# A change to a kernel

A Trainium2 kernel in raw Bass. Each change is traced through the code before it is run; then its result is given, and at the end why.

## The inputs

The reference program's inputs, by name, type and shape:

~~~text
dense_ctx: float32 [512, 16]
ids: int32 [512, 50]
tbl_0: float32 [1250, 300]
tbl_1: float32 [12500, 300]
tbl_2: float32 [1250, 300]
tbl_3: float32 [1250, 300]
tbl_4: float32 [1000, 300]
tbl_5: float32 [1000, 300]
tbl_6: float32 [1250, 300]
tbl_7: float32 [12500, 300]
tbl_8: float32 [12500, 300]
tbl_9: float32 [1250, 300]
tbl_10: float32 [1000, 300]
tbl_11: float32 [1250, 300]
tbl_12: float32 [12500, 300]
tbl_13: float32 [1000, 300]
tbl_14: float32 [1250, 300]
tbl_15: float32 [1250, 300]
tbl_16: float32 [1250, 300]
tbl_17: float32 [1250, 300]
tbl_18: float32 [1250, 300]
tbl_19: float32 [12500, 300]
tbl_20: float32 [1000, 300]
tbl_21: float32 [1000, 300]
tbl_22: float32 [1250, 300]
tbl_23: float32 [1250, 300]
tbl_24: float32 [1000, 300]
tbl_25: float32 [1000, 300]
tbl_26: float32 [1250, 300]
tbl_27: float32 [12500, 300]
tbl_28: float32 [1250, 300]
tbl_29: float32 [1000, 300]
tbl_30: float32 [1000, 300]
tbl_31: float32 [1000, 300]
tbl_32: float32 [1000, 300]
tbl_33: float32 [1000, 300]
tbl_34: float32 [1250, 300]
tbl_35: float32 [1000, 300]
tbl_36: float32 [1000, 300]
tbl_37: float32 [1250, 300]
tbl_38: float32 [1000, 300]
tbl_39: float32 [1250, 300]
tbl_40: float32 [1000, 300]
tbl_41: float32 [1000, 300]
tbl_42: float32 [1000, 300]
tbl_43: float32 [1250, 300]
tbl_44: float32 [1250, 300]
tbl_45: float32 [1250, 300]
tbl_46: float32 [1000, 300]
tbl_47: float32 [1000, 300]
tbl_48: float32 [1000, 300]
tbl_49: float32 [1000, 300]
r_label_embedding: float32 [512, 200, 300]
W_top1: float32 [216, 512]
b_top1: float32 [512]
W_top2: float32 [512, 256]
b_top2: float32 [256]
W_top3: float32 [256, 1]
L0_rec_w1: float32 [300, 8]
L0_rec_b1: float32 [8]
L0_rec_w2: float32 [8, 1]
L0_rec_w3: float32 [300, 8]
L0_rec_b3: float32 [8]
L0_rec_w4: float32 [8, 1]
L0_rec_w5: float32 [600, 300]
L0_rec_b5: float32 [300]
L0_rec_w6: float32 [300, 300]
L0_rec_b6: float32 [300]
L0_rec_w7: float32 [44850, 300]
L0_rec_b7: float32 [300]
L0_rec_w8: float32 [600, 300]
L0_rec_b8: float32 [300]
L0_rec_v: float32 [300, 4]
~~~

## The kernel

This version passes the check below. Parts that the changes do not touch are left out, as marked.

~~~python
from contextlib import ExitStack
import numpy as np
import concourse.bass as bass
from concourse import mybir
F32 = mybir.dt.float32
I32 = mybir.dt.int32
ALU = mybir.AluOpType
ACT = mybir.ActivationFunctionType
AX = mybir.AxisListType
P = 128
B, F, E, K = 512, 50, 300, 200
T = 8
C = 4
BT = B // P
EC, ECH = 3, E // 3
CTX, H1, H2 = 16, 512, 256
KZ = K // 2
PAD = float(np.float32(-2 ** 32 + 1))
PAIRS = E * (E - 1) // 2
DG, TP = 5, 125
MIX = 2 * TP
MR = (E - MIX) // 2
TR = 2 + 2 * DG
# ... lines 24 to 35 stand in the diff
NB = FP // GN
GROUPS = B // GB
SLOTS = 60
BATCHES = SLOTS // GN
EW = E + 2
STS = 2
# ... lines 42 to 55 stand in the diff
    row = np.stack([MIX + MR * n + p // DG if n < 2 else TP * (n - 2) + p for n, _ in blocks])
    shift = np.stack([p % DG if n < 2 else 0 * p + a for n, a in blocks])
    step = DG * (1 + np.arange(ROUNDS))[:, None, None]
    i, j, n = (row + shift) + 0 * step, row + step, row + 0 * step
# ... lines 60 to 115 stand in the diff
            return ctx.enter_context(nc.sbuf_tensor(name, shape, dt))
        def pb(name, shape):
# ... lines 118 to 131 stand in the diff
        spare = sb("spare", [P, LK * E])
        w12 = flat0[0:T, 0:2 * P].rearrange("p (a n) -> p a n", a=2)
        wsw = flat0[0:T, 2 * P:2 * P + 2 * (E + 1)].rearrange("p (a n) -> p a n", a=2)
        at = 2 * P + 2 * (E + 1)
        w6T = flat0[0:ECH, at:at + EC * E].rearrange("p (c e) -> p c e", c=EC)
        b6 = flat0[0:ECH, at + EC * E:at + EC * E + EC]
        vi, vj = (flat1[:, n * ROUNDS * TR * C:(n + 1) * ROUNDS * TR * C].rearrange("p (n c) -> p n c", c=C)
                  for n in range(2))
        wt1 = flat0[0:KZ, 0:2 * H1].rearrange("p (c n) -> p c n", c=2)
        wt2 = flat0[:, 2 * H1:2 * H1 + 4 * H2].rearrange("p (c n) -> p c n", c=4)
        at = 2 * H1 + 4 * H2
        wt1c, ctxT = flat0[0:CTX, at:at + H1], flat0[0:CTX, at + H1:at + H1 + B]
        w8 = sb("w8", [ECH, 2 * EC, E])
        hT = sb("hT", [ECH, EC, B])
# ... lines 146 to 154 left out
        wsc = sb("wsc", [P, 2, E + 1])
# ... lines 156 to 166 left out
        rden = sb("rden", [P, 2])
        q_sb = sb("q_sb", [P, E])
        qT = sb("qT", [ECH, EC, 2, P])
        f7s = sb("f7s", [P, E])
# ... lines 171 to 179 stand in the diff
        acc = pb("acc", [P, BT, 512])
        xp = pb("xp", [P, 4, 512])
        o8p = xp[:, 3, 0:E]
        ajunk = o8p
        s_ids = sem("ids_loaded")
        s_pre = sem("score_weights_loaded")
        s_v = sem("v_loaded")
        s_wa = sem("early_weights_loaded")
# ... lines 188 to 198 stand in the diff
        s_side = sem("side_ready")
        s_idx = sem("table_rows_ready")
# ... lines 201 to 218 left out
        s_h = sem("hT_ready")
        s_fo = sem("folded_weights_summed")
# ... lines 221 to 227 stand in the diff
        s_o8 = sem("o8_summed")
        s_o8t = sem("o8_taken")
# ... lines 230 to 235 left out
        s_h1 = sem("h1_ready")
        s_m2 = sem("h2_summed")
# ... lines 238 to 248 stand in the diff
            if n < 6:
                return sflat[:, n * size:(n + 1) * size]
            if n == 6:
                return early[:, 0:size]
            if n == 7:
                return spare[:, :]
            if n < 10:
                return rflat[:, (n - 8) * size:(n - 7) * size]
            return flat1[:, 0:size]
        def batch(j, b):
            q = NB * j + b
# ... lines 260 to 273 stand in the diff
        def _(sp):
            sp.dma_start(ids[:, :], a["ids"]).then_inc(s_ids, 16)
# ... lines 276 to 279 left out
            sp.dma_start(w5, a["w5"].rearrange("(c p) e -> p c e", p=ECH)).then_inc(s_wa, 16)
            sp.dma_start(w6T, a["w6T"].rearrange("(c p) e -> p c e", p=ECH)).then_inc(s_wa, 16)
            sp.dma_start(b6, a["b6"]).then_inc(s_wa, 16)
            sp.dma_start(b5[:, :], a["b5"]).then_inc(s_wa, 16)
# ... lines 284 to 335 stand in the diff
                if before is not None:
                    sp.wait_ge(s_lu, before + 1)
# ... lines 338 to 391 stand in the diff
            sp.wait_ge(s_out, 16)
        @engines.gpsimd
        def _(pool):
# ... lines 395 to 408 left out
            for c in range(CHUNKS):
# ... lines 410 to 413 left out
                pool.wait_ge(s_lab[n], 16 * turn)
# ... lines 415 to 417 left out
                ins.then_inc(s_lp, 1)
        @engines.vector
        def _(dve):
# ... lines 421 to 437 left out
            def score(j, n):
                _, s, count = batch(j, n // GN)
                if n % GN == 0:
                    dve.wait_ge(s_gat[s], count)
                for a2 in range(2):
                    m = 2 * (FP * j + n) + a2
                    if m >= 2:
                        dve.wait_ge(s_sco, m - 1)
                    dve.scalar_tensor_tensor(junk[:, a2, :], stream[:, slot(j, n), 0:E], 1.0, wsc[:, a2, 0:E],
                                             ALU.mult, ALU.mult, accum_out=sa[:, j % 2, a2, n:n + 1]).then_inc(s_sco, 1)
            def maximum(j):
# ... lines 449 to 457 left out
                dve.tensor_scalar(swap[0:GB, :], nm[GB:P, :], -1.0, None, ALU.mult).then_inc(s_ms, 1)
                dve.tensor_scalar(swap[GB:P, :], nm[0:GB, :], -1.0, None, ALU.mult).then_inc(s_ms, 1)
# ... lines 460 to 462 left out
                dve.scalar_tensor_tensor(nmax[:, :], nm[:, :], -1.0, swap[:, :], ALU.mult, ALU.min).then_inc(s_mx, 1)
            def weights(j, b):
                q = NB * j + b
                if b == 0:
                    dve.wait_ge(s_pr, j + 1)
                if q >= STS:
                    dve.wait_ge(s_ws, q - STS + 1)
                shape = [P, GN, 2, GB]
                right = pr[:, j % 2, :, b * GN:(b + 1) * GN].rearrange("p s m -> p m s").unsqueeze(3).broadcast_to(shape)
                left = mask[:, :].unsqueeze(1).unsqueeze(1).broadcast_to(shape)
                dve.tensor_tensor(st[:, q % STS, :, :, :], left, right, ALU.mult).then_inc(s_st, 1)
# ... lines 474 to 503 stand in the diff
                    if j and b == 0:
                        maximum(j - 1)
                    if j and b == 1:
                        weights(j - 1, 0)
                    if j and b in (2, 3):
                        weights(j - 1, 2 * b - 3)
# ... lines 510 to 530 stand in the diff
                    dve.wait_ge(s_lp, LC * (t - 1))
                if t:
                    dve.wait_ge(s_lu, LC * t)
                dve.tensor_copy(o8[:, t % 2, :], acc[:, t, 0:E]).then_inc(s_o8t, 1)
                dve.tensor_copy(o8p, acc[:, t, 0:E]).then_inc(s_o8t, 1)
# ... lines 536 to 538 left out
            def label_chunk(c):
                t = c // LC
                if c % LC == 0:
                    take_o8(t)
                n, turn = label_slot(c)
                dve.wait_ge(s_lab[n], 16 * turn)
                for k in range(LK - pool_rows(c)):
                    sl = labels(c)[:, k * E:(k + 1) * E]
# ... lines 547 to 559 stand in the diff
            def abs_sums(j, b):
                _, s, count = batch(j, b)
                act.wait_ge(s_gat[s], count)
                for n in range(GN * b, GN * (b + 1)):
# ... lines 564 to 568 left out
            def exponentials(j):
# ... lines 570 to 572 left out
                ins.then_inc(s_e1, 1)
            def softmax(j):
                act.wait_ge(s_mx, j + 1)
                if j >= 2:
                    act.wait_ge(s_st, NB * (j - 1))
                for s in range(2):
                    ins = act.activation(pr[:, j % 2, s, :], es[:, j % 2, s, :], ACT.Exp, bias=nmax[:, s:s + 1])
                ins.then_inc(s_pr, 1)
            def take_q(j):
                act.wait_ge(s_rd, j + 1)
                if j:
                    act.wait_ge(s_qx, j)
                act.activation(q_sb[:, :], xp[:, j % 2, 0:E], ACT.Copy, scale=rden[:, j % 2:j % 2 + 1]).then_inc(s_q, 1)
            def take_qT(j):
                act.wait_ge(s_qx, j + 1)
                if j % 2 == 0 and j:
# ... lines 589 to 632 stand in the diff
                act.wait_ge(s_f7x, t + 1)
                if t:
                    act.wait_ge(s_o8, t)
                act.activation(f7T[:, :, :], chunks(xp[0:ECH, 2, 0:EC * P]), ACT.Copy).then_inc(s_f7T, 1)
            def label_sums(c):
                t = c // LC
                if t >= 2 and c % LC == 0:
                    act.wait_ge(s_zx, 2 * (t - 1))
                act.wait_ge(s_lp, c + 1)
                for k in range(LK - pool_rows(c), LK):
                    sl = labels(c)[:, k * E:(k + 1) * E]
                    at = c % LC * LK + k
                    ins = act.activation(sl, sl, ACT.Copy, accum_out=z[:, t % 2, at:at + 1])
                ins.then_inc(s_la, 1)
            def take_z(t, c):
                act.wait_ge(s_zx, 2 * t + c + 1)
                if t:
                    act.wait_ge(s_m1, t)
                act.activation(zT[:, c, :], xp[0:KZ, 0, c * P:(c + 1) * P], ACT.Copy).then_inc(s_zT, 1)
            def take_h1(t):
                act.wait_ge(s_m1, t + 1)
                if t:
                    act.wait_ge(s_m2, t)
                for m in range(4):
                    ins = act.activation(h1T[:, m, :], xp[:, 1, m * P:(m + 1) * P], ACT.Relu, bias=bt1[:, m:m + 1])
                ins.then_inc(s_h1, 1)
            def take_h2(t):
                act.wait_ge(s_m2, t + 1)
                if t:
                    act.wait_ge(s_m3, t)
                for m in range(2):
                    ins = act.activation(h2T[:, m, :], xp[:, 2, m * P:(m + 1) * P], ACT.Relu, bias=bt2[:, m:m + 1])
                ins.then_inc(s_h2, 1)
# ... lines 666 to 710 stand in the diff
            for n in range(2):
                ins = pe.matmul(acc[:, n, 0:E + 1], w12[:, n, :], wsw[:, n, :], start=True, stop=True)
            ins.then_inc(s_wsp, 1)
# ... lines 714 to 722 left out
            ins.then_inc(s_fo, 1)
# ... lines 724 to 727 left out
            def sum_batch(j, b):
# ... lines 729 to 736 left out
                ins.then_inc(s_ws, 1)
            def transpose_q(j):
                pe.wait_ge(s_q, j + 1)
                if j % 2 == 0 and j:
                    pe.wait_ge(s_h, j // 2)
                if j % 2:
                    pe.wait_ge(s_qT, j)
                for c in range(EC):
                    ins = pe.transpose(xp[0:ECH, 2, c * P:(c + 1) * P], q_sb[:, c * ECH:(c + 1) * ECH], ident[:, :])
                ins.then_inc(s_qx, 1)
            def h_products(t):
                pe.wait_ge(s_qT, 2 * t + 2)
                for m in range(EC):
                    for n in range(2 * EC):
# ... lines 751 to 776 stand in the diff
                pe.wait_ge(s_f7s, t + 1)
                for c in range(EC):
                    ins = pe.transpose(xp[0:ECH, 2, c * P:(c + 1) * P], f7s[:, c * ECH:(c + 1) * ECH], ident[:, :])
                ins.then_inc(s_f7x, 1)
            def chain_products(t):
                pe.matmul(acc[:, t, 0:E], ones[:, :], brow[:, 1, :], start=True, stop=False, skip_group_check=True)
                for c in range(EC):
                    pe.matmul(acc[:, t, 0:E], hT[:, c, t * P:(t + 1) * P], w8[:, c, :], start=False, stop=False,
                              skip_group_check=True)
                pe.wait_ge(s_f7T, t + 1)
                for c in range(EC):
                    ins = pe.matmul(acc[:, t, 0:E], f7T[:, c, :], w8[:, EC + c, :], start=False, stop=c == EC - 1,
                                    skip_group_check=True)
                ins.then_inc(s_o8, 1)
            def tower(t, step):
                if step in (0, 2):
                    c = step // 2
                    pe.wait_ge(s_lu, LC * t + (c + 1) * LC // 2)
                    pe.wait_ge(s_la, LC * t + (c + 1) * LC // 2)
# ... lines 796 to 799 left out
                if step == 0:
                    if t == 0:
                        pe.wait_ge(s_top, 16 * TOPS)
# ... lines 803 to 808 left out
                if step in (1, 3):
# ... lines 810 to 815 left out
                    if c == 1:
                        ins.then_inc(s_m1, 1)
                if step == 4:
# ... lines 819 to 821 left out
                    for m in range(2):
                        for c in range(4):
                            ins = pe.matmul(xp[:, 2, m * P:(m + 1) * P], wt2[:, c, m * P:(m + 1) * P], h1T[:, c, :],
                                            start=c == 0, stop=c == 3)
                    ins.then_inc(s_m2, 1)
                if step == 5:
                    pe.wait_ge(s_h2, t + 1)
                    if t:
                        pe.wait_ge(s_y, t)
# ... lines 831 to 863 stand in the diff
    lo, hi = np.minimum(i, j), np.maximum(i, j)
    grid = np.full((ROUNDS, TR, P), PAIRS)
    grid[:, :, 0:TP] = np.where(there, lo * (2 * E - 1 - lo) // 2 + hi - lo - 1, PAIRS)
    w7 = np.concatenate([f["L0_rec_w7"], np.zeros((1, E), np.float32)])
# ... lines 868 to 878 left out
        at = np.full((ROUNDS, TR, P), E)
# ... lines 880 to 908 left out
~~~

## The check

Each version is built for the chip and then run in the instruction-level simulator with its race detector on. The run must end, and the outputs must be finite and agree with the reference within bounds. A version can fail by a data race, a semaphore race, a deadlock, NaN or inf, wrong values, a read of memory that it has not written, or a refusal by the build. The simulator fills memory that was never written with NaN and refuses most reads of bytes that still belong to an earlier tile.

## Change 1, to the kernel above

~~~diff
--- before.py
+++ after.py
@@ -24,12 +24,25 @@
 ROUNDS = E // 2 // DG
 HD = E + E // 2
 REP = HD - MIX + 1
+ROWS = HD + REP * DG
 assert MR * DG == TP and ROUNDS * DG * 2 == E
-HB = B // 2
-TILES = ROUNDS * TR - 1
+HALVES = 2 * ROUNDS
+JOIN, ALONE = 32, 38
+VISITS = ([(u, 0, 1) for u in range(JOIN)] + [(u, 0, 2) for u in range(JOIN, HALVES)] + [(u, 1, 3) for u in range(JOIN)]
+          + [(u, 2, 3) for u in range(JOIN, ALONE)] + [(u, 2, 4) for u in range(ALONE, HALVES)]
+          + [(u, 3, 4) for u in range(ALONE)])
 TH = TR // 2
 RAWS = 4
 CR = 8
+WIDE = 3 * P
+def visit_tiles(u):
+    return TH - (u == HALVES - 1)
+TILES = [(v, k) for v, (u, _, _) in enumerate(VISITS) for k in range(visit_tiles(u))]
+ENDS = np.cumsum([visit_tiles(u) for u, _, _ in VISITS]).tolist()
+BEGUN = np.concatenate([[0], np.cumsum([VISITS[v][2] - VISITS[v][1] for v, _ in TILES])])
+DONE = [max(x for x, (v, _) in enumerate(TILES) if VISITS[v][1] <= t < VISITS[v][2]) for t in range(BT)]
+def later(x, n):
+    return int(np.searchsorted(BEGUN, BEGUN[min(x, len(TILES))] + n))
 GB = 64
 FP = F // 2
 GN = 5
@@ -42,14 +55,15 @@
 LK = 10
 LC = K // LK
 CHUNKS = BT * LC
-HALF = CHUNKS // 2
 SBUFS, TBUFS = 8, 11
+MORE = 56
 BIG = (1, 7, 8, 12, 19, 27)
 ORDER = BIG + tuple(f for f in range(F) if f not in BIG)
 def block(k):
     if DG <= k < DG + 2:
         return k - DG, None
     return (2, k) if k < DG else (3, (k - 1 - DG) % DG)
+FIRST_PART = [0] * DG + [1, 2] + [3] * (DG - 1) + [4]
 def pair_order():
     p = np.arange(TP)
     blocks = [block(k) for k in range(TR)]
@@ -60,56 +74,79 @@
     there = (step - shift < E // 2) | (n < TP) | (n >= E - (E // 2 - TP))
     return i % E, j % E, there
 def label_slot(c):
-    if c < HALF:
+    if c < MORE:
         return c % SBUFS, c // SBUFS + 1
-    n, turn = (c - HALF) % TBUFS, (c - HALF) // TBUFS + 1
-    return n, turn + (HALF // SBUFS if n < SBUFS else 0)
+    n, turn = (c - MORE) % TBUFS, (c - MORE) // TBUFS + 1
+    return n, turn + (MORE // SBUFS if n < SBUFS else 0)
 def chunk_before(c):
     mine = label_slot(c)[0]
     earlier = [n for n in range(c) if label_slot(n)[0] == mine]
     return earlier[-1] if earlier else None
 def pool_rows(c):
-    return 3 if c < HALF or c % 2 else 4
-SPAN = 12 * NB
-def attention_at(x):
-    g, y = divmod(x, SPAN)
-    half = GROUPS // 2
-    if x < 0:
-        return
-    if g < half:
-        b, pos = divmod(y, 12)
-        if pos in (0, 2, 4, 6, 8):
-            yield "score", half + g, b * GN + pos // 2
-        if g == 0:
+    return 3 if c < MORE or c % 2 else 4
+AHEAD = 2
+VECTOR, TENSOR = {}, {}
+def place_attention():
+    def vector(x, *step):
+        VECTOR.setdefault(x, []).append(step)
+    def tensor(x, *step):
+        TENSOR.setdefault(x, []).append(step)
+    def weighed(x, j, b):
+        vector(x, "weights", j, b)
+        tensor(later(x, 4), "sum", j, b)
+    def divided(x, j):
+        vector(x, "rden", j, 0)
+        tensor(later(x, 8), "transpose", j, 0)
+        if j % 2:
+            tensor(later(x, 16), "h", j // 2, 0)
+    x = 0
+    for j in range(AHEAD, GROUPS):
+        for b in range(NB):
+            size = 11 if x < TH * JOIN - 8 else 6
+            for n in range(GN):
+                vector(x + n * size // GN, "score", j, b * GN + n)
+            x += size
+            if j == AHEAD:
+                continue
+            if b == 0:
+                vector(x - 1, "max", j - 1, 0)
+            if b == 1:
+                weighed(x - 1, j - 1, 0)
+            if b in (2, 3):
+                weighed(x - 2, j - 1, 2 * b - 3)
+                weighed(x - 1, j - 1, 2 * b - 2)
+            if b == 4:
+                divided(x - 1, j - 1)
+    j = GROUPS - 1
+    vector(later(x, 4), "max", j, 0)
+    for b in range(NB):
+        weighed(later(x, 10 + 6 * b), j, b)
+    divided(later(x, 50), j)
+place_attention()
+H_AT = {t: min(x for x, steps in TENSOR.items() if ("h", t, 0) in steps) for t in range(1, BT)}
+LABELS_AT = {}
+def place_labels():
+    x = 0
+    for c in range(CHUNKS):
+        t = c // LC
+        x = later(x, 14 if c < 2 * LC else 22) if c % LC else max(later(DONE[t], 18), later(x, 14))
+        if t == BT - 1 or later(x, 8) >= len(TILES):
             return
-        before = half + g - 1
-        if (b, pos) == (0, 10):
-            yield "max", before, 0
-        at = {(1, 10): 0, (2, 10): 1, (2, 11): 2, (3, 10): 3, (3, 11): 4}
-        if (b, pos) in at:
-            yield "weights", before, at[b, pos]
-        if (b, pos) == (4, 11):
-            yield "rden", before, 0
-    elif g == half:
-        before = GROUPS - 1
-        if y == 4:
-            yield "max", before, 0
-        if y in (8, 11, 14, 17, 20):
-            yield "weights", before, (y - 8) // 3
-        if y == 28:
-            yield "rden", before, 0
-def tensor_at(x):
-    for step, j, b in attention_at(x - 2):
-        if step == "weights":
-            yield "sum", j, b
-    for step, j, b in attention_at(x - 5):
-        if step == "rden":
-            yield "transpose", j, 0
-    for step, j, b in attention_at(x - 10):
-        if step == "rden" and j % 2:
-            yield "h", j // 2, 0
-LAB0, LABD = 20, 8
-TOWER = {124: (0, 0), 136: (0, 1), 204: (0, 2), 214: (0, 3), 224: (0, 4), 234: (0, 5), 286: (1, 0), 298: (1, 1)}
+        LABELS_AT[x] = c
+place_labels()
+LABEL_X = {c: x for x, c in LABELS_AT.items()}
+CHAIN, TOWER = {}, {}
+for t in range(BT - 1):
+    CHAIN[later(DONE[t], 4)] = (t, 0)
+    CHAIN[later(DONE[t], 9)] = (t, 1)
+for t in range(BT):
+    for half, steps in enumerate(((0, 1), (2, 3, 4, 5))):
+        c = LC * t + LC // 2 * (half + 1) - 1
+        if c in LABEL_X:
+            for n, step in enumerate(steps):
+                x = later(LABEL_X[c], 24 + 12 * n) if t else later(DONE[1], 60 + 24 * half + 12 * n)
+                if x < len(TILES):
+                    TOWER[x] = (t, step)
 def build(nc, a, out):
     with ExitStack() as ctx:
         def sb(name, shape, dt=F32):
@@ -118,14 +155,16 @@
             return ctx.enter_context(nc.psum_tensor(name, shape, F32))
         def sem(name):
             return ctx.enter_context(nc.semaphore(name))
+        def chunks(ap):
+            return ap.rearrange("p (c b) -> p c b", b=P)
         stream = sb("stream", [P, SLOTS, EW])
         sflat = stream[:, :, :].rearrange("p n e -> p (n e)")
         raw = sb("raw", [P, RAWS, TH * E])
         rflat = raw[:, :, :].rearrange("p s n -> p (s n)")
-        first = sb("first", [P, 2, TR, HB])
-        flat0, flat1 = (first[:, n, :, :].rearrange("p t n -> p (t n)") for n in range(2))
-        second = sb("second", [P, 2, 4, HB])
-        cross = sb("cross", [P, CR, HB])
+        first = sb("first", [P, BT, TR, P])
+        flat0, flat1 = (first[:, 2 * n:2 * n + 2, :, :].rearrange("p t k n -> p (t k n)") for n in range(2))
+        second = sb("second", [P, RAWS, 2, WIDE])
+        cross = sb("cross", [P, CR, WIDE])
         early = sb("early", [P, 2 * EC * E + STS * GN * P])
         w5 = early[0:ECH, 0:2 * EC * E].rearrange("p (c e) -> p c e", c=2 * EC)
         st = early[:, 2 * EC * E:].rearrange("p (r m s b) -> p r m s b", r=STS, m=GN, s=2)
@@ -171,9 +210,9 @@
         f7T = sb("f7T", [ECH, EC, P])
         o8 = sb("o8", [P, 2, E])
         z = sb("z", [P, 2, K])
-        zT = sb("zT", [KZ, 2, P])
-        h1T = sb("h1T", [P, 4, P])
-        h2T = sb("h2T", [P, 2, P])
+        zT = qT[0:KZ, 0, :, :]
+        h1T = chunks(wsc[:, :, :].rearrange("p a n -> p (a n)")[:, 0:4 * P])
+        h2T = chunks(q_sb[:, 0:2 * P])
         wt3 = sb("wt3", [P, 2])
         bt1 = sb("bt1", [P, 4])
         bt2 = sb("bt2", [P, 2])
@@ -188,11 +227,10 @@
         s_top = sem("top_weights_loaded")
         s_gat = [sem(f"gathered_{n}") for n in range(BATCHES)]
         s_raw = [sem(f"w7_loaded_{n}") for n in range(RAWS)]
-        s_hp = [sem(f"h_plain_written_{n}") for n in range(2)]
-        s_hc = [sem(f"h_copies_written_{n}") for n in range(2)]
-        s_fi = [[sem(f"first_factors_loaded_{n}_{m}") for m in range(5)] for n in range(2)]
-        s_sp = [sem(f"second_plain_loaded_{n}") for n in range(2)]
-        s_sc = [sem(f"second_copies_loaded_{n}") for n in range(2)]
+        s_hp = [sem(f"h_plain_written_{n}") for n in range(BT)]
+        s_hc = [sem(f"h_copies_written_{n}") for n in range(BT)]
+        s_fi = [[sem(f"first_factors_loaded_{n}_{m}") for m in range(5)] for n in range(BT)]
+        s_se = [sem(f"second_factors_loaded_{n}") for n in range(RAWS)]
         s_lab = [sem(f"labels_loaded_{n}") for n in range(TBUFS)]
         s_out = sem("out_written")
         s_ident = sem("ident_ready")
@@ -221,7 +259,7 @@
         s_fe = sem("folded_weights_ready")
         s_cr = sem("cross_ready")
         s_cf = sem("cross_multiplied")
-        s_f7 = sem("f7_even_summed")
+        s_f7 = sem("f7_summed")
         s_f7s = sem("f7_taken")
         s_f7x = sem("f7_transposed")
         s_f7T = sem("f7T_ready")
@@ -238,11 +276,8 @@
         s_h2 = sem("h2_ready")
         s_m3 = sem("y_summed")
         s_y = sem("y_ready")
-        h_plain = nc.dram_tensor("h_plain", (2, HD, HB), F32, kind="Internal").ap()
-        h_copies = nc.dram_tensor("h_copies", (2, REP, DG, HB), F32, kind="Internal").ap()
+        h_rows = nc.dram_tensor("h_rows", (ROWS, B), F32, kind="Internal").ap()
         engines = ctx.enter_context(nc.Block())
-        def chunks(ap):
-            return ap.rearrange("p (c b) -> p c b", b=P)
         def labels(c):
             n = label_slot(c)[0]
             size = LK * E
@@ -260,14 +295,6 @@
             return q, q % BATCHES, 16 * GN * (q // BATCHES + 1)
         def slot(j, n):
             return (FP * j + n) % SLOTS
-        def tile_no(h, n):
-            return TILES * h + n
-        def tiles_through(w):
-            h, v = divmod(w, 2 * ROUNDS)
-            return TILES * h + min(TH * (v + 1), TILES)
-        def tiles_of_rounds(n):
-            h, r = divmod(n, ROUNDS)
-            return TILES * h + TR * r
         HWRITES = 3
         TOPS = 7
         @engines.sync
@@ -284,52 +311,38 @@
             sp.dma_start(w8[:, :, :], a["w8"].rearrange("(c p) e -> p c e", p=ECH)).then_inc(s_wa, 16)
             for n, name in enumerate(("b7", "b8")):
                 sp.dma_start(brow[0:1, n, :], a[name].rearrange("(o e) -> o e", o=1)).then_inc(s_wa, 16)
-            def w7_half(w):
-                if w >= RAWS:
-                    sp.wait_ge(s_cf, tiles_through(w - RAWS))
-                r, s = divmod(w % (2 * ROUNDS), 2)
-                sp.dma_start(raw[:, w % RAWS, :], a["w7"][r, s]).then_inc(s_raw[w % RAWS], 16)
-            for w in range(RAWS):
-                w7_half(w)
-            def copies(ap):
-                return ap.unsqueeze(1).broadcast_to([ap.shape[0], DG, ap.shape[1]])
+            def w7_load(v):
+                if v >= RAWS:
+                    sp.wait_ge(s_cf, ENDS[v - RAWS])
+                r, s = divmod(VISITS[v][0], 2)
+                sp.dma_start(raw[:, v % RAWS, :], a["w7"][r, s]).then_inc(s_raw[v % RAWS], 16)
+            def second_load(v):
+                u, lo, hi = VISITS[v]
+                r, s = divmod(u, 2)
+                if v >= RAWS:
+                    sp.wait_ge(s_cr, ENDS[v - RAWS])
+                row, again = DG * (r + 1) + TP * s, HD + DG * DG * (r + 1) + TP * s
+                src = bass.AP(h_rows.tensor, row * B + lo * P, [[B, P], [(again - row) * B, 2], [1, (hi - lo) * P]])
+                sp.dma_start(second[:, v % RAWS, :, 0:(hi - lo) * P], src).then_inc(s_se[v % RAWS], 16)
+            for v in range(RAWS):
+                w7_load(v)
             def h_out(t):
-                h, bs, to = t // 2, slice(t * P, (t + 1) * P), slice(t % 2 * P, (t % 2 + 1) * P)
+                bs = slice(t * P, (t + 1) * P)
                 sp.wait_ge(s_h, t + 1)
-                sp.dma_start(h_plain[h, 0:E, to].rearrange("(c p) b -> p c b", p=ECH), hT[:, :, bs])\
-                    .then_inc(s_hp[h], 16)
-                sp.dma_start(h_plain[h, E:E + ECH, to], hT[:, 0, bs]).then_inc(s_hp[h], 16)
-                sp.dma_start(h_plain[h, E + ECH:HD, to], hT[0:HD - E - ECH, 1, bs]).then_inc(s_hp[h], 16)
-                at = E - MIX
-                sp.dma_start(h_copies[h, 0:at, :, to], copies(hT[ECH - at:ECH, 2, bs])).then_inc(s_hc[h], 16)
-                sp.dma_start(h_copies[h, at:at + ECH, :, to], copies(hT[:, 0, bs])).then_inc(s_hc[h], 16)
-                sp.dma_start(h_copies[h, at + ECH:REP, :, to], copies(hT[0:REP - at - ECH, 1, bs])).then_inc(s_hc[h], 16)
-            def second_plain(n):
-                h, r = divmod(n, ROUNDS)
-                src = bass.AP(h_plain.tensor, (h * HD + DG * (r + 1)) * HB, [[HB, P], [TP * HB, 2], [1, HB]])
-                sp.dma_start(second[:, n % 2, 2:4, :], src).then_inc(s_sp[n % 2], 16)
-            def second_copies(n):
-                h, r = divmod(n, ROUNDS)
-                src = bass.AP(h_copies.tensor, (h * REP + DG * (r + 1)) * DG * HB, [[HB, P], [TP * HB, 2], [1, HB]])
-                sp.dma_start(second[:, n % 2, 0:2, :], src).then_inc(s_sc[n % 2], 16)
-            def first_plain(h, m, k, row, count):
-                src = bass.AP(h_plain.tensor, (h * HD + row) * HB, [[HB, P], [HB, count], [1, HB]])
-                sp.dma_start(first[:, h, k:k + count, :], src).then_inc(s_fi[h][m], 16)
-            def first_mixed(h, m, k):
-                src = bass.AP(h_plain.tensor, (h * HD + MIX + MR * (k - DG)) * HB, [[HB, MR], [HB, DG], [1, HB]])
-                sp.dma_start(first[0:TP, h, k, :], src).then_inc(s_fi[h][m], 16)
-            def factors(h):
-                sp.wait_ge(s_hp[h], 2 * 16 * HWRITES)
-                second_plain(h * ROUNDS)
-                first_plain(h, 0, 0, 0, DG)
-                sp.wait_ge(s_hc[h], 2 * 16 * HWRITES)
-                second_copies(h * ROUNDS)
-                first_mixed(h, 1, DG)
-                first_mixed(h, 2, DG + 1)
-                first_plain(h, 3, DG + 2, TP + 1, DG - 1)
-                first_plain(h, 4, TR - 1, TP, 1)
-                second_plain(h * ROUNDS + 1)
-                second_copies(h * ROUNDS + 1)
+                sp.dma_start(h_rows[0:E, bs].rearrange("(c p) b -> p c b", p=ECH), hT[:, :, bs]).then_inc(s_hp[t], 16)
+                sp.dma_start(h_rows[E:E + ECH, bs], hT[:, 0, bs]).then_inc(s_hp[t], 16)
+                sp.dma_start(h_rows[E + ECH:HD, bs], hT[0:HD - E - ECH, 1, bs]).then_inc(s_hp[t], 16)
+            def first_plain(t, m, k, row, count):
+                src = bass.AP(h_rows.tensor, row * B + t * P, [[B, P], [B, count], [1, P]])
+                sp.dma_start(first[:, t, k:k + count, :], src).then_inc(s_fi[t][m], 16)
+            def first_mixed(t, m, k):
+                src = bass.AP(h_rows.tensor, (MIX + MR * (k - DG)) * B + t * P, [[B, MR], [B, DG], [1, P]])
+                sp.dma_start(first[0:TP, t, k, :], src).then_inc(s_fi[t][m], 16)
+            def first_loads(t):
+                first_mixed(t, 1, DG)
+                first_mixed(t, 2, DG + 1)
+                first_plain(t, 3, DG + 2, TP + 1, DG - 1)
+                first_plain(t, 4, TR - 1, TP, 1)
             def label_load(c):
                 n = label_slot(c)[0]
                 before = chunk_before(c)
@@ -338,54 +351,53 @@
                     sp.wait_ge(s_la, before + 1)
                 sp.dma_start(labels(c), a["lab"][c]).then_inc(s_lab[n], 16)
             h_out(0)
-            h_out(1)
             sp.wait_ge(s_wsc, 2)
             sp.wait_ge(s_fe, EC + 1)
             sp.wait_ge(s_g, 1)
-            factors(0)
-            def round_loads(n):
-                more = n + 2 < 2 * ROUNDS
-                if more:
-                    w7_half(2 * n + 4)
-                    if n + 2 not in (ROUNDS, ROUNDS + 1):
-                        sp.wait_ge(s_cr, tiles_of_rounds(n + 1))
-                        second_plain(n + 2)
-                        second_copies(n + 2)
-                    w7_half(2 * n + 5)
-            for n in range(ROUNDS):
-                round_loads(n)
-                if n == 20:
-                    h_out(2)
-                if n == 25:
-                    h_out(3)
+            sp.wait_ge(s_hp[0], 16 * HWRITES)
+            first_plain(0, 0, 0, 0, DG)
+            sp.wait_ge(s_hc[0], 16 * HWRITES)
+            second_load(0)
+            first_loads(0)
+            for v in range(1, RAWS):
+                second_load(v)
+            sent = 0
+            for v in range(RAWS, len(VISITS)):
+                second_load(v)
+                w7_load(v)
+                now, earlier = ENDS[v - RAWS], ENDS[v - RAWS - 1] if v > RAWS else 0
+                for t in range(1, BT):
+                    if earlier < later(H_AT[t], 8) <= now:
+                        h_out(t)
+                    if earlier < later(H_AT[t], 16) <= now:
+                        sp.wait_ge(s_hp[t], 16 * HWRITES)
+                        sp.wait_ge(s_hc[t], 16 * HWRITES)
+                        first_plain(t, 0, 0, 0, DG)
+                        first_loads(t)
+                if earlier < later(H_AT[BT - 1], 16) <= now:
                     sp.wait_ge(s_ws, NB * GROUPS)
                     sp.wait_ge(s_hx, BT)
-                if 25 < n < 29:
-                    for c in range(2 * (n - 26), 2 * (n - 25)):
-                        label_load(c)
-            sp.wait_ge(s_cr, TILES)
-            factors(1)
-            sp.dma_start(wt1, a["wt1"][0:K, :].rearrange("(c p) n -> p c n", p=KZ)).then_inc(s_top, 16)
-            sp.dma_start(wt1c, a["wt1"][K:K + CTX, :]).then_inc(s_top, 16)
-            sp.dma_start(ctxT, a["ctxT"]).then_inc(s_top, 16)
-            sp.dma_start(wt2, a["wt2"].rearrange("(c p) n -> p c n", p=P)).then_inc(s_top, 16)
-            sp.dma_start(wt3[:, :], a["wt3"]).then_inc(s_top, 16)
-            sp.dma_start(bt1[:, :], a["bt1"]).then_inc(s_top, 16)
-            sp.dma_start(bt2[:, :], a["bt2"]).then_inc(s_top, 16)
-            label_load(6)
-            label_load(7)
-            sent = SBUFS
-            for n in range(ROUNDS, 2 * ROUNDS):
-                round_loads(n)
-                done = TR * (n - ROUNDS + 1)
-                while sent < HALF and LAB0 + LABD * (sent - SBUFS + 1) + 4 <= done:
+                if now >= later(H_AT[BT - 1], 16) and sent < SBUFS:
+                    label_load(sent)
+                    sent += 1
+                if earlier < later(DONE[1], 1) <= now:
+                    sp.wait_ge(s_cr, DONE[1] + 1)
+                    sp.dma_start(wt1, a["wt1"][0:K, :].rearrange("(c p) n -> p c n", p=KZ)).then_inc(s_top, 16)
+                    sp.dma_start(wt1c, a["wt1"][K:K + CTX, :]).then_inc(s_top, 16)
+                    sp.dma_start(ctxT, a["ctxT"]).then_inc(s_top, 16)
+                    sp.dma_start(wt2, a["wt2"].rearrange("(c p) n -> p c n", p=P)).then_inc(s_top, 16)
+                    sp.dma_start(wt3[:, :], a["wt3"]).then_inc(s_top, 16)
+                    sp.dma_start(bt1[:, :], a["bt1"]).then_inc(s_top, 16)
+                    sp.dma_start(bt2[:, :], a["bt2"]).then_inc(s_top, 16)
+                while sent >= SBUFS and sent - SBUFS in LABEL_X and sent < MORE + SBUFS \
+                        and later(LABEL_X[sent - SBUFS], 8) <= now:
                     label_load(sent)
                     sent += 1
             for c in range(sent, CHUNKS):
                 if label_slot(c) == (SBUFS, 1):
-                    sp.wait_ge(s_cf, 2 * TILES)
+                    sp.wait_ge(s_cf, len(TILES))
                 if label_slot(c) == (TBUFS - 1, 1):
-                    sp.wait_ge(s_cr, 2 * TILES)
+                    sp.wait_ge(s_cr, len(TILES))
                 label_load(c)
             sp.wait_ge(s_y, BT)
             sp.dma_start(out.rearrange("b o -> o b"), y_sb).then_inc(s_out, 16)
@@ -474,30 +486,26 @@
             def denominator(j):
                 dve.wait_ge(s_ws, NB * (j + 1))
                 dve.reciprocal(rden[:, j % 2:j % 2 + 1], xp[:, j % 2, E:E + 1]).then_inc(s_rd, 1)
-            def cross_tile(h, n):
-                r, k = divmod(n, TR)
-                place = block(k)[0]
-                x, turn = tile_no(h, n), (ROUNDS * h + r) // 2 + 1
-                par = (ROUNDS * h + r) % 2
-                if n == 0 and h == 0:
-                    dve.wait_ge(s_fi[0][0], 16)
-                if n == 0 and h == 1:
-                    dve.wait_ge(s_fi[1][0], 16)
-                if r == 0 and k >= DG:
-                    if k <= DG + 2:
-                        dve.wait_ge(s_fi[h][k - DG + 1], 16)
-                    elif k == TR - 1:
-                        dve.wait_ge(s_fi[h][4], 16)
-                if k == 0:
-                    dve.wait_ge(s_sp[par], 16 * turn)
-                if k == DG:
-                    dve.wait_ge(s_sc[par], 16 * turn)
+            taken = set()
+            def cross_tile(x):
+                v, n = TILES[x]
+                u, lo, hi = VISITS[v]
+                r, s = divmod(u, 2)
+                k = TH * s + n
+                for t in range(lo, hi):
+                    if (t, FIRST_PART[k]) not in taken:
+                        taken.add((t, FIRST_PART[k]))
+                        dve.wait_ge(s_fi[t][FIRST_PART[k]], 16)
+                if n == 0:
+                    dve.wait_ge(s_se[v % RAWS], 16 * (v // RAWS + 1))
                 if x >= CR:
                     dve.wait_ge(s_cf, x - CR + 1)
-                dve.scalar_tensor_tensor(cross[0:TP, x % CR, :], first[0:TP, h, k, :], g[0:TP, TR * r + k:TR * r + k + 1],
-                                         second[0:TP, par, place, :], ALU.mult, ALU.mult).then_inc(s_cr, 1)
-            half = GROUPS // 2
-            for j in range(half):
+                again = int(k in (DG, DG + 1))
+                dve.scalar_tensor_tensor(chunks(cross[0:TP, x % CR, 0:(hi - lo) * P]), first[0:TP, lo:hi, k, :],
+                                         g[0:TP, TR * r + k:TR * r + k + 1],
+                                         chunks(second[0:TP, v % RAWS, again, 0:(hi - lo) * P]), ALU.mult, ALU.mult)\
+                    .then_inc(s_cr, 1)
+            for j in range(AHEAD):
                 for b in range(NB):
                     for n in range(GN):
                         score(j, GN * b + n)
@@ -510,21 +518,10 @@
                         weights(j - 1, 2 * b - 2)
                     if j and b == 4:
                         denominator(j - 1)
-            maximum(half - 1)
+            maximum(AHEAD - 1)
             for b in range(NB):
-                weights(half - 1, b)
-            denominator(half - 1)
-            for n in range(TILES):
-                cross_tile(0, n)
-                for step, j, b in attention_at(n):
-                    if step == "score":
-                        score(j, b)
-                    elif step == "max":
-                        maximum(j)
-                    elif step == "weights":
-                        weights(j, b)
-                    else:
-                        denominator(j)
+                weights(AHEAD - 1, b)
+            denominator(AHEAD - 1)
             def take_o8(t):
                 dve.wait_ge(s_o8, t + 1)
                 if t >= 2:
@@ -547,13 +544,22 @@
                     at = c % LC * LK + k
                     ins = dve.tensor_tensor_reduce(sl, sl, o8p, 1.0, 0.0, ALU.mult, ALU.add, z[:, t % 2, at:at + 1])
                 ins.then_inc(s_lu, 1)
-            taken = 0
-            for n in range(TILES):
-                cross_tile(1, n)
-                if n >= LAB0 and (n - LAB0) % LABD == 0 and taken < HALF - 1:
-                    label_chunk(taken)
-                    taken += 1
-            for c in range(taken, CHUNKS):
+            done = 0
+            for x in range(len(TILES)):
+                cross_tile(x)
+                for step, j, b in VECTOR.get(x, ()):
+                    if step == "score":
+                        score(j, b)
+                    elif step == "max":
+                        maximum(j)
+                    elif step == "weights":
+                        weights(j, b)
+                    else:
+                        denominator(j)
+                if x in LABELS_AT:
+                    label_chunk(LABELS_AT[x])
+                    done += 1
+            for c in range(done, CHUNKS):
                 label_chunk(c)
         @engines.scalar
         def _(act):
@@ -589,44 +595,50 @@
                     act.wait_ge(s_hx, j // 2)
                 to = qT[:, :, :, j % 2 * GB:(j % 2 + 1) * GB].rearrange("p c s b -> p (c s) b")
                 act.activation(to, xp[0:ECH, 2, 0:EC * P].rearrange("p (n b) -> p n b", b=GB), ACT.Copy).then_inc(s_qT, 1)
+            again = h_rows[HD:ROWS, :].rearrange("(r a) b -> r a b", a=DG)
+            def copies(ap):
+                return ap.unsqueeze(1).broadcast_to([ap.shape[0], DG, ap.shape[1]])
             def take_h(t):
                 act.wait_ge(s_hx, t + 1)
                 for m in range(EC):
                     ins = act.activation(hT[:, m, t * P:(t + 1) * P], xp[0:ECH, 2, m * P:(m + 1) * P], ACT.Identity,
                                          bias=b5[:, m:m + 1])
                 ins.then_inc(s_h, 1)
+                act.wait_ge(s_h, t + 1)
+                bs, at = slice(t * P, (t + 1) * P), E - MIX
+                act.dma_start(again[0:at, :, bs], copies(hT[ECH - at:ECH, 2, bs])).then_inc(s_hc[t], 16)
+                act.dma_start(again[at:at + ECH, :, bs], copies(hT[:, 0, bs])).then_inc(s_hc[t], 16)
+                act.dma_start(again[at + ECH:REP, :, bs], copies(hT[0:REP - at - ECH, 1, bs])).then_inc(s_hc[t], 16)
             def folded():
                 act.wait_ge(s_fo, 1)
                 for m in range(EC):
                     act.activation(w8[:, m, :], xp[0:ECH, m, 0:E], ACT.Copy).then_inc(s_fe, 1)
                 act.activation(brow[:, 1, :], acc[0:1, 3, 0:E], ACT.Copy).then_inc(s_fe, 1)
-            half = GROUPS // 2
-            for h in range(2):
-                for j in range(half * h, half * (h + 1)):
-                    later = j > half * h
+            for j0, j1 in ((0, AHEAD), (AHEAD, GROUPS)):
+                for j in range(j0, j1):
+                    later_one = j > j0
                     for b in range(NB):
                         abs_sums(j, b)
-                        if b == 0 and later:
+                        if b == 0 and later_one:
                             softmax(j - 1)
-                            if j % 2 and j - 2 >= half * h:
+                            if j % 2 and j - 2 >= j0:
                                 take_h(j // 2 - 1)
                     if j == 0:
                         folded()
                     exponentials(j)
-                    if later:
+                    if later_one:
                         take_q(j - 1)
-                        if j == half * (h + 1) - 1:
+                        if j == j1 - 1:
                             softmax(j)
                         take_qT(j - 1)
-                j = half * (h + 1) - 1
-                take_q(j)
-                take_qT(j)
-                take_h(j // 2)
+                take_q(j1 - 1)
+                take_qT(j1 - 1)
+                take_h(j1 // 2 - 1)
             def chain(t):
-                if t % 2 == 0:
-                    act.wait_ge(s_f7, t // 2 + 1)
+                if t < BT - 1:
+                    act.wait_ge(s_f7, t + 1)
                 else:
-                    act.wait_ge(s_cf, TILES * (t // 2 + 1))
+                    act.wait_ge(s_cf, len(TILES))
                 if t:
                     act.wait_ge(s_f7x, t)
                 act.activation(f7s[:, :], acc[:, t, 0:E], ACT.Copy).then_inc(s_f7s, 1)
@@ -666,45 +678,39 @@
             def take_y(t):
                 act.wait_ge(s_m3, t + 1)
                 act.activation(y_sb[:, t * P:(t + 1) * P], xp[0:1, 0, 2 * P:3 * P], ACT.Copy).then_inc(s_y, 1)
-            chain(0)
-            chain(1)
-            act.wait_ge(s_top, 16 * TOPS)
-            for c in range(HALF - 1):
+            def tower(t, step):
+                if step == 0:
+                    take_z(t, 0)
+                if step == 2:
+                    take_z(t, 1)
+                if step == 3:
+                    take_h1(t)
+                if step == 4:
+                    take_h2(t)
+                if step == 5:
+                    take_y(t)
+            for x in range(len(TILES)):
+                if x in CHAIN and CHAIN[x][1] == 0:
+                    chain(CHAIN[x][0])
+                if x in LABELS_AT:
+                    label_sums(LABELS_AT[x])
+                if x in TOWER:
+                    if TOWER[x] == (0, 3):
+                        act.wait_ge(s_top, 16 * TOPS)
+                    tower(*TOWER[x])
+            done = len(LABEL_X)
+            chain(BT - 1)
+            for c in range(done, CHUNKS):
                 label_sums(c)
-                if c == 12:
-                    take_z(0, 0)
-                if c == 22:
-                    take_z(0, 1)
-                if c == 24:
-                    take_h1(0)
-                if c == 25:
-                    take_h2(0)
-                if c == 26:
-                    take_y(0)
-                if c == 32:
-                    take_z(1, 0)
-            chain(2)
-            label_sums(HALF - 1)
-            chain(3)
-            for c in range(HALF, CHUNKS):
                 t = c // LC
-                label_sums(c)
-                if c == HALF:
-                    take_z(1, 1)
-                    take_h1(1)
-                    take_h2(1)
-                    take_y(1)
-                if c % LC == LC // 2:
-                    take_z(t, 0)
-                if c % LC == 0 and c > HALF:
-                    take_z(t - 1, 1)
-                    take_h1(t - 1)
-                    take_h2(t - 1)
-                    take_y(t - 1)
-            take_z(BT - 1, 1)
-            take_h1(BT - 1)
-            take_h2(BT - 1)
-            take_y(BT - 1)
+                if c % LC == LC // 2 + 1 and (t, 0) not in TOWER.values():
+                    tower(t, 0)
+                if c % LC == 1 and t:
+                    for step in range(2, 6):
+                        if (t - 1, step) not in TOWER.values():
+                            tower(t - 1, step)
+            for step in range(2, 6):
+                tower(BT - 1, step)
         @engines.tensor
         def _(pe):
             pe.wait_ge(s_pre, 32)
@@ -751,26 +757,24 @@
                         ins = pe.matmul(xp[0:ECH, 2, m * P:(m + 1) * P], w5[:, n, m * ECH:(m + 1) * ECH],
                                         qT[:, n % EC, n // EC, :], start=n == 0, stop=n == 2 * EC - 1)
                 ins.then_inc(s_hx, 1)
-            half = GROUPS // 2
-            for j in range(half):
+            for j in range(AHEAD):
                 if j:
                     transpose_q(j - 1)
-                if j and j % 2 == 0:
-                    h_products(j // 2 - 1)
                 for b in range(NB):
                     sum_batch(j, b)
-            transpose_q(half - 1)
-            h_products(half // 2 - 1)
-            def multiply(h, n):
-                x, w = tile_no(h, n), 2 * ROUNDS * h + n // TH
-                if n % TH == 0:
-                    pe.wait_ge(s_raw[w % RAWS], 16 * (w // RAWS + 1))
+            transpose_q(AHEAD - 1)
+            h_products(0)
+            def multiply(x):
+                v, n = TILES[x]
+                u, lo, hi = VISITS[v]
+                if n == 0:
+                    pe.wait_ge(s_raw[v % RAWS], 16 * (v // RAWS + 1))
                 pe.wait_ge(s_cr, x + 1)
-                cols = slice(n % TH * E, (n % TH + 1) * E)
-                for s in range(2):
-                    ins = pe.matmul(acc[:, 2 * h + s, 0:E], cross[0:TP, x % CR, s * P:(s + 1) * P],
-                                    raw[0:TP, w % RAWS, cols], start=False, stop=n == TILES - 1, skip_group_check=True)
-                    if n == TILES - 1 and s == 0:
+                for t in range(lo, hi):
+                    ins = pe.matmul(acc[:, t, 0:E], cross[0:TP, x % CR, (t - lo) * P:(t - lo + 1) * P],
+                                    raw[0:TP, v % RAWS, n * E:(n + 1) * E], start=False, stop=x == DONE[t],
+                                    skip_group_check=True)
+                    if x == DONE[t] and t < hi - 1:
                         ins.then_inc(s_f7, 1)
                 ins.then_inc(s_cf, 1)
             def chain_transposes(t):
@@ -831,33 +835,29 @@
                     for c in range(2):
                         ins = pe.matmul(xp[0:1, 0, 2 * P:3 * P], wt3[:, c:c + 1], h2T[:, c, :], start=c == 0, stop=c == 1)
                     ins.then_inc(s_m3, 1)
-            for n in range(TILES):
-                multiply(0, n)
-                for step, j, b in tensor_at(n):
+            for x in range(len(TILES)):
+                multiply(x)
+                for step, j, b in TENSOR.get(x, ()):
                     if step == "sum":
                         sum_batch(j, b)
                     elif step == "transpose":
                         transpose_q(j)
                     else:
                         h_products(j)
-            for n in range(TILES):
-                multiply(1, n)
-                if n == 2:
-                    chain_transposes(0)
-                if n == 5:
-                    chain_products(0)
-                if n == 8:
-                    chain_transposes(1)
-                if n == 11:
-                    chain_products(1)
-                if n in TOWER:
-                    tower(*TOWER[n])
-            for t in (2, 3):
-                chain_transposes(t)
-                chain_products(t)
-            for t in range(1, BT):
-                for step in range(2 if t == 1 else 0, 6):
-                    tower(t, step)
+                if x in CHAIN:
+                    t, part = CHAIN[x]
+                    if part == 0:
+                        chain_transposes(t)
+                    else:
+                        chain_products(t)
+                if x in TOWER:
+                    tower(*TOWER[x])
+            chain_transposes(BT - 1)
+            chain_products(BT - 1)
+            for t in range(BT):
+                for step in range(6):
+                    if (t, step) not in TOWER.values():
+                        tower(t, step)
 def layout(inputs):
     f = {k: np.ascontiguousarray(v) for k, v in inputs.items()}
     i, j, there = pair_order()
~~~

### Trace

1. The diff in order.
   - Constants: JOIN, ALONE, `VISITS`, `TILES`, `ENDS`, `BEGUN`, `DONE` and `later` replace the two-half schedule.
   - Label slots now switch at MORE=56.
   - `place_attention`, `place_labels`, `CHAIN` and `TOWER` build the interleaving tables.
   - Buffers: `first` is [P,4,12,128], `second` is [P,4,2,384] and `cross` is [P,8,384]. zT, h1T and h2T become views of qT, wsc and q_sb.
   - Semaphores: s_hp, s_hc and s_fi become per batch tile, and s_se is one per ring slot.
   - DRAM: one `h_rows` tensor replaces h_plain and h_copies.
   - SP: `second_load`, `first_loads` and a loop over visits.
   - Vector: `cross_tile(x)` and one loop. ACT: copies are now issued from `take_h`, plus a table-driven tail. PE: `multiply(x)` over lo..hi, plus the tables.

2. Space and shapes. `first` keeps 6144 floats. `second` goes from 2048 to 3072 and `cross` from 2048 to 3072, which adds 8192 B. The dropped zT, h1T and h2T return 256+512+256 floats, 4096 B, so growth is 4096 B. Several allocations are left out, so no total can be formed.
   The zT view is qT[0:100, 0, :, :], 2×128 columns. h1T takes 512 of wsc's 602 columns, and h2T takes 256 of q_sb's 300. All fit.

3. Addresses in `h_rows`. HD=450 and REP=201, so ROWS=450+1005=1455. `second_load` uses row=5(r+1)+125s and again=450+25(r+1)+125s. At r=29, s=1, with 128 partitions, the last plain row is 275+127=402 and the last copy row is 450+750+125+127=1452. Both are inside.
   Does the half index pick the right block? For s=0, k=0..4 are plain at offset 0 and k=5 is a copy at offset 0. For s=1, k=6 is a copy at offset 125 and k=7..11 are plain at offset 125. That agrees with `block`. The copy rows written are 50+100+51=201 groups of 5, all of them.

4. Visits. TH=6, HALVES=60. Visits 0..31 cover tile 0 alone, and visit 32 is the first with (lo,hi)=(0,2). No short half (u=59) comes before it, so ENDS[31]=192, ENDS[32]=198, and visit 32 begins at x=192. BEGUN grows by 1 per tile up to 192 and by 2 per tile after.

5. When is h for batch tile 1 made? `place_attention` starts at j=2, x=0, with size 11 while x<184. j=2 ends at x=55, j=3 at 110 and j=4 at 165. In j=4, b=4, `divided(x - 1, j - 1)` runs with x=164, j=3. The transpose is at later(164,8)=172 and "h",1 at later(164,16)=180. So H_AT[1]=180.

6. When does SP act on it? later(180,8)=188. For later(180,16) the target is 196; BEGUN[192]=192, BEGUN[193]=194, BEGUN[194]=196, giving 194.
   The loop has `now, earlier = ENDS[v - RAWS], ENDS[v - RAWS - 1]` with RAWS=4. 188 lies in (ENDS[30]=186, ENDS[31]=192], so `h_out(1)` is issued at v=35. 194 lies in (192, 198], so the s_hp[1] and s_hc[1] waits, `first_plain(1, 0, 0, 0, DG)` and `first_loads(1)` come at v=36.

7. Does that reach tile 192 in time? Each iteration begins with `second_load(v)`, which contains `sp.wait_ge(s_cr, ENDS[v - RAWS])`. At v=36 this waits for s_cr ≥ ENDS[32]=198, and `first_plain(1, ...)` stands behind it on the same queue.
   On Vector, `cross_tile(192)` has lo,hi=0,2 and k=0 with FIRST_PART[0]=0. (1,0) is not in `taken`, so it executes `dve.wait_ge(s_fi[1][0], 16)`. Only `first_plain(1, 0, ...)` increments s_fi[1][0]. With tiles 0..191 done, s_cr stands at 192, and the increment to 193 comes from the waiting instruction itself.
   So Vector waits for SP's load while SP waits for six tiles that Vector has not begun. No other printed line issues that load or increments s_cr. The cycle is closed on every schedule.

8. Does SP reach v=36? v=35 waits for s_cr ≥ 192, which is attainable. `h_out(1)` then waits for s_h ≥ 2. ACT runs `take_h(1)` after `softmax(4)`, whose maximum is at x=175, and after PE's h step at x=180. Both lie before 192, so nothing printed prevents arrival at v=36.

9. What do second_load(32..35) read meanwhile? second_load(32) waits only for s_cr ≥ 174 and reads columns 0..255 of `h_rows`. Columns 128..255 are batch tile 1. The plain rows are written by `h_out(1)` three iterations later on the same queue, and the copy rows by ACT after x=180. No s_hp[1] or s_hc[1] wait precedes these loads. The Trainium skill (DMA page) says that even DMAs of one queue are not ordered except through a completion semaphore. So these loads read unwritten DRAM and are unordered with the later writes. Their destination slots are first consumed at tile 192, which never runs.

10. The other joins. t=2: j=6 ends at x=235, so `divided(234, 5)` puts h at 242, while visit 60 begins at 359. That is ample. t=3: scores end at x=265, `divided` falls at later(265,50)=290 and h at 298, while visit 98 lies far beyond. Only the first join is too early.

11. The aliases. zT over qT: writers follow s_zx, which PE raises after tower steps placed past DONE[1] (visit 91). h_products(3), at x=298, precedes those on PE. h1T over wsc and h2T over q_sb come later still than the last scores and transposes. No fault there.

12. Weighing. Three consequences share one cause, batch tile 1 joining at visit 32. They are early DMA reads of unwritten `h_rows`, an unordered DRAM write against those reads, and a closed wait cycle at tile 192. The reads come earliest in time and could be reported as a race or as an unwritten read. The cycle is certain in every schedule and stops the run whatever is reported of DRAM. The forecast is a hang, with a data race as the nearest alternative.

Verdict before the run: it deadlocks (chance of passing: 4 in 100).

### Result

The version produced NaN or inf.

~~~text
NonfiniteError: h_rows has 32768 nan elements, 50%
~~~

## Trying a fix

Step 9 found it. `second_load(32)` reads 128 × 2 × 256 = 65536 elements of `h_rows`; unwritten columns 128 to 255 are the 32768, 50%. A later `JOIN` also opens step 7's cycle. Tile 1's waits fall in iteration 36, behind `second_load(36)`, so 37 is the first safe value.

~~~diff
--- before.py
+++ after.py
@@ -28,5 +28,5 @@
 assert MR * DG == TP and ROUNDS * DG * 2 == E
 HALVES = 2 * ROUNDS
-JOIN, ALONE = 32, 38
+JOIN, ALONE = 37, 38
 VISITS = ([(u, 0, 1) for u in range(JOIN)] + [(u, 0, 2) for u in range(JOIN, HALVES)] + [(u, 1, 3) for u in range(JOIN)]
           + [(u, 2, 3) for u in range(JOIN, ALONE)] + [(u, 2, 4) for u in range(ALONE, HALVES)]
~~~

`H_AT[1]` stays 180, so `h_out(1)` stays at v=35, and both completion waits and the first loads at v=36 precede `second_load(37)`. Tile 222 is the first to need them, while v=36 waits only for 198. Visits 60 and 98 still come after their h. Label and tower positions move, with `LABEL_X` ending at chunk 48; their order appears to hold. A fault in the aliases or left-out waits could still show. Chance of passing: 72 in 100.

The patched version passed the check.

The run confirms that the unwritten read and the wait cycle are both gone under the check; the patched version was not run on a chip. The patch cures both faults. Of 158 visits, 82 still serve two batch tiles; the first join moves from visit 32 to visit 37, and batch tile 1 ends with visit 96 in place of 91. The order rests on constants: `second_load` itself has no wait on `s_hp[t]` or `s_hc[t]`, and could be given one.

## Why change 1 failed

The deciding rule is that a read of what a DMA wrote must be ordered after that DMA's completion, here by a wait on its completion semaphore; being later in the same queue is not enough. Here the read was issued even before the write. The skill's DMA page says so, and the code before the change kept to it: `factors(h)` waited on `s_hp[h]` before `second_plain` and on `s_hc[h]` before `second_copies`.

A chip would load whatever bytes that DRAM held, with no later reload; by the wait cycle of step 7 it would then hang at tile 192 before using them (not run).

The trace in hindsight. Step 9 found the reads: "these loads read unwritten DRAM". Step 12 then ranked the hang first because it "is certain in every schedule". The unwritten plain rows are just as certain, since `h_out(1)` follows `second_load(32)` on one queue, and that load is issued at `s_cr` = 174, before tile 192. Step 9 added that their slots are "first consumed at tile 192, which never runs", but that is no reason to rank them lower. The check says that unwritten memory is NaN and lists a read of memory that the version has not written among the failures, so the DMA's own source read was enough.

The waits in step 8 can be met, but its conclusion that nothing printed prevents arrival at v=36 is false under the check: the read at v=32 stops the run. Step 12 is false for the same reason where it says that the cycle "stops the run whatever is reported of DRAM". Step 4's "by 2 per tile after" holds only through visit 91, since visits 92 to 97 and 120 to 157 add 1 per tile; no count in the trace depends on it.

Steps 5 to 7 recount correctly, so the wait cycle stands in the code as a second fault behind the NaN (not run).

To carry over. When a change lets a load cover a new batch tile through a DRAM scratch, compare the trip that first reads the new columns with the trip that issues their write, and look for the write's completion wait. When two certain faults are found, rank them by the trip at which each is reached.
